# A change to a kernel

A Trainium2 kernel in raw Bass. Each change is traced through the code before it is run; then its result is given, and at the end why.

## The inputs

From the reference program:

~~~python
kernel_name = 'mk_gnn_resnorm_d1_gnn_r8_40db97'
~~~

The reference program's inputs, by name, type and shape:

~~~text
x: float32 [6250, 128]
src: int32 [100000]
dst: int32 [100000]
edge_type_8: int32 [100000]
node_type_8: int32 [6250]
L0_gnn_w_comp_k: float32 [8, 4]
L0_gnn_w_basis_k: float32 [4, 16384]
L0_gnn_w_comp_q: float32 [8, 4]
L0_gnn_w_basis_q: float32 [4, 16384]
L0_gnn_w_comp_v: float32 [8, 4]
L0_gnn_w_basis_v: float32 [4, 16384]
L0_gnn_w_comp_a: float32 [8, 4]
L0_gnn_w_basis_a: float32 [4, 16384]
L0_gnn_relation_pri: float32 [8, 8]
L0_gnn_relation_att: float32 [8, 8, 16, 16]
L0_gnn_relation_msg: float32 [8, 8, 16, 16]
L0_gnn_loop_weight: float32 [128, 128]
L0_gnn_bias: float32 [128]
~~~

## The kernel

This version passes the check below. Parts that the changes do not touch are left out, as marked.

~~~python
import concourse.bass as bass
from concourse import mybir
from contextlib import ExitStack
def graph_transformer_layer(
    nc: bass.Bass,
    x: bass.AP,
    src: bass.AP,
    dst: bass.AP,
    edge_type: bass.AP,
    node_type: bass.AP,
    comp_k: bass.AP,
    basis_k: bass.AP,
# ... lines 13 to 22 left out
    bias: bass.AP,
    out: bass.AP,
):
    f32, i32, bf16 = mybir.dt.float32, mybir.dt.int32, mybir.dt.bfloat16
    ALU, ACT, AX = mybir.AluOpType, mybir.ActivationFunctionType, mybir.AxisListType
    P = 128
    N, D = x.shape
    E = src.shape[0]
    T, H, DK, _ = rel_att.shape
    NB = comp_k.shape[1]
# ... lines 33 to 35 left out
    BLOCKS = -(-N // P)
    NP = BLOCKS * P
    CB = 7
    CHUNKS = BLOCKS // CB
    CN = CB * P
    HALF = CN // 2
    assert CHUNKS * CB == BLOCKS and CN % 2 == 0 and HALF <= 512
    G = 32
    NBATCH = G // 4
    IL = 16
    IH = G // IL
    TROWS = 112
    TPR = 7
    TILES = TROWS * TPR
# ... lines 50 to 53 left out
    GROUPS = -(-(TILES + BLOCKS - 1) // G)
    IPR = 7
    ITEMS = P * IPR
    assert GROUPS * G <= ITEMS and GROUPS % 2 == 0
    W = D + H
# ... lines 59 to 62 left out
    WORK = 4 * P + 2 * 4 * P + 2 * 4 * D + WR * 4 * W + 2 * IH * P + 3 * IH * P
# ... lines 64 to 70 left out
    with ctx:
# ... lines 72 to 75 left out
        def sem(name):
            return ctx.enter_context(nc.semaphore(name))
# ... lines 78 to 88 left out
        agg = sb("agg", [P, BLOCKS * W])
# ... lines 90 to 96 left out
        kv = sb("kv", [P, 2 * G * 2 * D])
        onehot = sb("onehot", [P, 2 * G * P])
        work = sb("work", [P, WORK])
        seg = sb("seg", [P, 2 * (IH * P + 1)])
        rows8 = sb("rows8", [1, 3 * H * G])
        end_run = sb("end_run", [1, 2 * H * G + 2])
        end_out = sb("end_out", [1, 2 * H * G])
# ... lines 104 to 106 left out
        idx_now = [sb(f"idx_now{r}", [P, G], i32) for r in range(2)]
# ... lines 108 to 110 left out
            def take(self, n, rows=P):
                self.at += n
                assert self.at <= self.size
                return self.tensor[0:rows, self.at - n:self.at]
# ... lines 115 to 118 left out
        wv = s2.take(WR * 4 * W).rearrange("p (r u w) -> p r u w", r=WR, u=4)
# ... lines 120 to 123 left out
        s1 = Space(kv, 2 * G * 2 * D)
# ... lines 125 to 140 left out
        h1 = Space(onehot, 2 * G * P)
# ... lines 142 to 149 left out
        fc = h1.take(IPR * 6).rearrange("p (k c) -> p k c", k=6)
        ic = h1.take(IPR * 3).bitcast(i32).rearrange("p (k c) -> p k c", k=3)
        pad_rows = h1.take(3 * P, PADT).bitcast(i32)
        coef_q = Space(onehot, 2 * G * P, at=2 * G * P - BLOCKS * NB).take(BLOCKS * NB)
        assert h1.at <= 2 * G * P - BLOCKS * NB
        a0 = Space(agg, BLOCKS * W)
        rows3 = a0.take(TPR * 3 * P)
        pairs.append(rows3[:, 0:2 * TILES])
        s0i = rows3.bitcast(i32)
        tdst = s0i[0:TROWS, 0:TPR * P].rearrange("p (c e) -> p c e", c=TPR)
        irows = s0i.rearrange("p (c k e) -> p c k e", c=IPR, k=3)
        irow = s0i.rearrange("p (c f) -> p c f", c=IPR)
        lanes = a0.take(IPR * P).rearrange("p (c e) -> p c e", c=IPR)
        krow = a0.take(3 * ITEMS, 1).rearrange("p (k i) -> p k i", k=3)
        etf = tfl[:, 0:IPR * P].rearrange("p (c e) -> p c e", c=IPR)
        srcf = pairs[0][:, 0:IPR * P].rearrange("p (c e) -> p c e", c=IPR)
        biasr = neg_lane[:, :].rearrange("p (c e) -> p c e", c=IPR)
        hq = Space(onehot, 2 * G * P - BLOCKS * NB, at=G * P)
        Bq = hq.take(NB * D)
        x_q = [hq.take(CN) for _ in range(2)]
        xTq = hq.take(CN)
        s3 = Space(kv, 2 * G * 2 * D)
        x3 = [s3.take(CN) for _ in range(2)]
        xT3 = [s3.take(CN) for _ in range(2)]
        y = [s3.take(CN) for _ in range(2)]
        yo = s3.take(CN)
        anT = s3.take(2 * NB * P).rearrange("p (r b n) -> p r b n", r=2, b=NB)
        rden = s3.take(CB * H).rearrange("p (c h) -> p c h", c=CB)
        factor = [s3.take(NB * CB * H).rearrange("p (b c h) -> p b c h", b=NB, c=CB) for _ in range(2)]
# ... lines 179 to 184 stand in the diff
        PB = [pb(f"pb{i}") for i in range(8)]
        s_const = sem("s_const")
        s_bases_loaded = sem("s_bases_loaded")
        s_last_weights_loaded = sem("s_last_weights_loaded")
        s_comp_loaded = sem("s_comp_loaded")
        s_relations_loaded = sem("s_relations_loaded")
        s_setup = sem("s_setup")
        s_tile_rows = sem("s_tile_rows")
        s_tile_dst = sem("s_tile_dst")
        s_tile_blocks_out = sem("s_tile_blocks_out")
        s_tile_blocks_in = sem("s_tile_blocks_in")
        s_scan = sem("s_scan")
        s_chain = sem("s_chain")
        s_pair_made = sem("s_pair_made")
        s_column = sem("s_column")
        s_item_rows = sem("s_item_rows")
        s_item_blocks = sem("s_item_blocks")
        s_item_keys = sem("s_item_keys")
        s_item_starts = sem("s_item_starts")
        s_lanes_rows = sem("s_lanes_rows")
        s_stage0 = sem("s_stage0")
        s_items_turned = sem("s_items_turned")
        s_items_copied = sem("s_items_copied")
        s_x_loaded = [sem(f"s_x_loaded{r}") for r in range(2)]
        s_node_types_loaded = [sem(f"s_node_types_loaded{r}") for r in range(2)]
        s_x_turned = sem("s_x_turned")
        s_xT_copied = sem("s_xT_copied")
        s_types = sem("s_types")
# ... lines 213 to 224 left out
        s_x_again = [sem(f"s_x_again{r}") for r in range(2)]
        s_x_again_turned = sem("s_x_again_turned")
        s_x_again_copied = sem("s_x_again_copied")
        s_q_product = sem("s_q_product")
        s_q_first = sem("s_q_first")
        s_q_terms = sem("s_q_terms")
        s_indices = [sem(f"s_indices{r}") for r in range(2)]
        s_segments = [sem(f"s_segments{r}") for r in range(2)]
        s_gathered = [[sem(f"s_gathered{r}_{b}") for b in range(NBATCH)] for r in range(2)]
        s_squares = sem("s_squares")
        s_one_hot = sem("s_one_hot")
        s_one_hot_turned = sem("s_one_hot_turned")
        s_spread_copied = sem("s_spread_copied")
        s_edge_queries = sem("s_edge_queries")
        s_products = sem("s_products")
        s_scores = sem("s_scores")
        s_scores_turned = sem("s_scores_turned")
        s_ends_turned = sem("s_ends_turned")
        s_carried_turned = sem("s_carried_turned")
        s_tops_turned = sem("s_tops_turned")
        s_rise_placed = sem("s_rise_placed")
        s_carry_terms = sem("s_carry_terms")
        s_maxima = sem("s_maxima")
        s_weights = sem("s_weights")
        s_rise = sem("s_rise")
        s_rescaled = sem("s_rescaled")
        s_weighted = sem("s_weighted")
        s_item_sums = sem("s_item_sums")
# ... lines 253 to 260 stand in the diff
        s_products_copied = sem("s_products_copied")
        s_block_multiplied = sem("s_block_multiplied")
        s_layer_out = sem("s_layer_out")
        s_residual = sem("s_residual")
        s_stats = sem("s_stats")
# ... lines 266 to 271 stand in the diff
        TERMS = 2 * NB
        XU = ((0, 4), (4, CB))
        def slot_uses(slot):
            return len(range(slot, BLOCKS, SLOTS))
        def copied(n):
            return n * RG + (RG if n < BLOCKS - 1 else 2)
        def stage_of(n, g):
            return stage[:, n % SLOTS, :, :].rearrange("p t (k q c) -> p k t q c", k=2, q=RG)[:, :, :, g, :]
        def bank_of(g):
            return PB[4 + g][:, :].rearrange("p (k t c) -> p k t c", k=2, t=T)
        TILES_AT, STARTS_AT, BIAS_AT, QUERIES_AT = 4, 8, 24, BLOCKS - 4
        COLUMNS_AT = [12, 13, 15, 16, 18, 19, 20]
        ITEMS_AT = [34, 35, 37, 38]
        ITEM_TURNS = [(0, 0, 4), (0, 4, IPR), (1, 0, 4), (1, 4, IPR)]
        MX_SCAN, MX_CARRY, MX_TOP, MX_DIFF, MX = 2, 12, 17, 18, 20
        V3 = 3
        XAT = 3
# ... lines 289 to 295 stand in the diff
        QBANK = [4, 5, 6, 7, 0, 1, 3]
        QGROUPS = [(0, 2), (2, 4), (4, CB)]
        mark = {}
        def weights_of(b):
            return PB[1][:, b % 2 * 4 * H:(b % 2 + 1) * 4 * H].rearrange("p (u h) -> p u h", u=4)
        def known(g):
            return isinstance(g, int)
        def after(engine, s, base, per, k):
            if known(base) and base * per + k <= 0:
                return
            engine.wait_ge(s, base * per + k)
        def hold(engine):
            engine.wait_ge(s_const, 8)
        def hold_apart(engine):
            engine.sem_inc(s_hold, 1)
        @block.vector
        def _(dve):
            n = [0]
            def did(ins, name=None):
                n[0] += 1
                ins.then_inc(s_setup, 1)
                if name:
                    mark[name] = n[0]
                dve.wait_ge(s_setup, n[0])
            v = nc.vector
            did(v.memset(comp, 0.0), "comp_zero")
            did(v.memset(att, 0.0))
            did(v.memset(msg, 0.0), "rel_zero")
            for r in range(2):
# ... lines 325 to 341 left out
            def terms(n):
# ... lines 343 to 345 left out
                for b in range(NB):
                    if b % 2 == 0:
                        dve.wait_ge(s_projected, n * 2 + b // 2 + 1)
                    for kind in range(2):
# ... lines 350 to 352 left out
                        if b == 0:
                            v.tensor_scalar(o, of, c, None, ALU.mult).then_inc(s_terms, 1)
                        else:
                            dve.wait_ge(s_terms, n * TERMS + 2 * (b - 1) + kind + 1)
                            v.scalar_tensor_tensor(o, of, c, o, ALU.mult, ALU.add).then_inc(s_terms, 1)
            def scale_relations():
                dve.wait_ge(s_relations_loaded, 16 * 3 * H)
                a3 = att.rearrange("p (t d) -> p t d", t=T)
                did(v.scalar_tensor_tensor(a3, a3, SCALE, pri.unsqueeze(2).broadcast_to([P, T, RW]),
                                           ALU.mult, ALU.mult), "att")
# ... lines 363 to 382 left out
            def items():
# ... lines 384 to 389 left out
                did(v.tensor_scalar(fc[:, 5, :], fc[:, 1, :], float(P), None, ALU.mult), "item_block")
            def bias_terms():
# ... lines 392 to 398 left out
                for k in range(3):
                    did(v.tensor_copy(bias3[32 * k:32 * k + 32, :], bias_p[32 * k:32 * k + 32, k, :]), "bias")
# ... lines 401 to 444 left out
            def combine(ch):
                for c0, c1 in QGROUPS:
                    for b in range(1, NB):
                        for c in range(c0, c1):
                            if b == 1:
                                dve.wait_ge(s_q_first, ch * CB + c + 1)
                            else:
                                dve.wait_ge(s_q_terms, (ch * CB + c0) * (NB - 1) + (b - 2) * (c1 - c0) + c - c0 + 1)
                            o = q_all[:, bass.ds((ch * CB + c) * D, D)]
                            v.scalar_tensor_tensor(o, PB[QBANK[c]][:, b * D:(b + 1) * D],
                                                   coef_q[:, bass.ds((ch * CB + c) * NB + b, 1)], o,
                                                   ALU.mult, ALU.add).then_inc(s_q_terms, 1)
            combine(0)
            with dve.Fori(1, CHUNKS) as ch:
                combine(ch)
            def rows_of(par, b):
                o = (par * G + b * 4) * 2 * D
                return kv[:, o:o + 4 * 2 * D].rearrange("p (u f) -> p u f", u=4)
            def products(g, par, use, b):
                dve.wait_ge(s_gathered[par][b], use * 64 + 64)
                dve.wait_ge(s_edge_queries, g * NBATCH + b + 1)
                v.tensor_tensor(prod[:, b % 2, :, :], rows_of(par, b)[:, :, 0:D],
                                PB[2 + b % 2][:, :].rearrange("p (u d) -> p u d", u=4), ALU.mult)\
# ... lines 468 to 478 left out
            HG = H * G
# ... lines 480 to 484 left out
            def maxima(g, par, use):
# ... lines 486 to 502 left out
                def carried():
# ... lines 504 to 507 left out
                    step(v.memset(r8[:, 2, :, G - 1:G], -BIG))
# ... lines 509 to 538 left out
                def differences():
# ... lines 540 to 544 left out
                    v.tensor_copy(run_out, ahead[:, G - 1::G])
                    step(v.tensor_scalar(delta, delta, carries[0:1, bass.ds(g * G, 1)], None, ALU.mult))
                    assert k[0] == MX
                return scans, carried, tops, differences
            def weigh(g, par, b):
# ... lines 550 to 552 left out
                v.tensor_tensor(w[:, :, 0:D].rearrange("p u (h k) -> p u h k", h=H),
                                rows.rearrange("p u (h k) -> p u h k", h=H),
                                weights_of(b).unsqueeze(3).broadcast_to([P, 4, H, DK]), ALU.mult)\
                    .then_inc(s_weighted, 1)
            def blocks_of(g, i, count):
                return nc.values_load_multi_w_load_instructions(
                    iblk[0:1, bass.ds(g * G + i, count)], engines=(dve.engine,), min_val=0,
                    max_val=BLOCKS - 1, skip_runtime_bounds_check_because="clamped when written")[1]
            def rescale(g):
                (blk,) = blocks_of(g, 0, 1)
                a = agg[:, bass.ds(blk * W, W)]
                dve.wait_ge(s_rise, g + 1)
                after(dve, s_added, g, G, 0)
                v.tensor_tensor(a[:, 0:D].rearrange("p (h k) -> p h k", h=H),
                                a[:, 0:D].rearrange("p (h k) -> p h k", h=H),
                                rise[:, :].unsqueeze(2).broadcast_to([P, H, DK]), ALU.mult)\
                    .then_inc(s_rescaled, 1)
                v.tensor_tensor(a[:, D:W], a[:, D:W], rise[:, :], ALU.mult).then_inc(s_rescaled, 1)
                dve.wait_ge(s_rescaled, g * 2 + 2)
            def adding(g, halves, banks=SBANKS):
# ... lines 573 to 576 left out
                def add(i):
                    if i % 2 == 0:
                        dve.wait_ge(s_item_sums, g * 2 * NBATCH + i // 2 + 1)
                    after(dve, s_added, g, G, i)
                    a = agg[:, bass.ds(blks[i - first] * W, W)]
                    v.tensor_tensor(a, a, PB[banks[i // 2 % len(banks)]][:, (i % 2) * 256:(i % 2) * 256 + W],
                                    ALU.add).then_inc(s_added, 1)
# ... lines 584 to 626 left out
                            extra[1]()
                            merge(adds, [my_scores])
                        else:
                            merge(adds, [mine] + extra + [my_scores])
            dve.wait_ge(s_stage0, STAGE0)
            group(0, 0, 0, 0)
            group(1, 1, 0, 1)
            with dve.Fori(1, GROUPS // 2) as it:
                group(it * 2, 0, it, 2)
                group(it * 2 + 1, 1, it, 2)
            g = GROUPS - 1
            late = adding(g - 1, ADDS[0] + ADDS[1])
            for k, steps in enumerate(maxima(g, 1, GROUPS // 2 - 1)):
                late[2 * k]()
                late[2 * k + 1]()
                steps()
            late[8]()
            late[9]()
            weigh(g, 1, 0)
            rescale(g)
            weigh(g, 1, 1)
            for b in range(NBATCH):
                merge(adding(g, range(2 * b, 2 * b + 2), LAST_SBANKS), [lambda: weigh(g, 1, b + 2)] if b + 2 < NBATCH else [])
            dve.wait_ge(s_added, GROUPS * G)
            v.memset(eps, EPS)
            def chained(ins, s, base, k):
                ins.then_inc(s, 1)
                dve.wait_ge(s, base + k)
            def products3(ch, par):
# ... lines 656 to 672 stand in the diff
                    dve.wait_ge(s_layer_out, ch * 2 + h + 1)
                    v.scalar_tensor_tensor(y[par][:, c0 * D:c1 * D], PB[4 + 2 * par + h][:, 0:(c1 - c0) * D],
                                           0.0, x3[par][:, c0 * D:c1 * D], ALU.max, ALU.add)\
                        .then_inc(s_residual, 1)
                    dve.wait_ge(s_residual, ch * 2 + h + 1)
                    for c in range(c0, c1):
                        v.bn_stats(stats[:, c, :], y[par][:, c * D:(c + 1) * D]).then_inc(s_stats, 1)
                dve.wait_ge(s_stats, ch * CB + CB)
                after(dve, s_normalised, ch, CB, 0)
# ... lines 682 to 693 stand in the diff
            def stage3(ch, par, first=False, final=False):
                if not final:
                    products3(ch + 1, 1 - par)
                if not first:
                    normalise(ch - 1, 1 - par)
                residual(ch, par)
            products3(0, 0)
            stage3(0, 0, first=True)
            stage3(1, 1)
            with dve.Fori(1, CHUNKS // 2) as it:
# ... lines 704 to 710 stand in the diff
                after(sp, s_x_turned, ch - 1, 2, 0)
                rest = N - (CHUNKS - 1) * CN - (CB - 1) * P if ch == CHUNKS - 1 else P
                xi = x_in[ch % 2].rearrange("p (c d) -> p c d", c=CB)
                sp.dma_start(xi[:, 0:CB - 1, :],
                             x[ch * CN:ch * CN + (CB - 1) * P, :].rearrange("(c p) d -> p c d", p=P))\
                    .then_inc(s_x_loaded[ch % 2], 16)
                sp.dma_start(xi[0:rest, CB - 1, :], x[ch * CN + (CB - 1) * P:ch * CN + (CB - 1) * P + rest, :])\
                    .then_inc(s_x_loaded[ch % 2], 16)
            def types_chunk(ch):
                if ch < 2:
                    sp.wait_ge(s_setup, mark[f"types_zero{ch}"])
                after(sp, s_types, ch - 1, 1, 0)
                many = N - (CHUNKS - 1) * CN if ch == CHUNKS - 1 else CN
                for k in range(3):
                    sp.dma_start(ntype[ch % 2][32 * k:32 * k + T, 0:many],
                                 node_type[ch * CN:ch * CN + many].rearrange("(a n) -> a n", a=1)
                                 .broadcast_to([T, many])).then_inc(s_node_types_loaded[ch % 2], 16)
            x_chunk(0)
            sp.wait_ge(s_setup, mark["comp_zero"])
            for k in range(3):
                for j, w in ((2, comp_a), (3, comp_q)):
                    sp.dma_start(comp[32 * k:32 * k + T, j * NB:(j + 1) * NB], w).then_inc(s_comp_loaded, 16)
            types_chunk(0)
            for kind, w in enumerate((basis_k, basis_v)):
                sp.dma_start(Bkv[:, :, kind, :], w.rearrange("b (i o) -> i b o", o=D)).then_inc(s_bases_loaded, 16)
            sp.wait_ge(s_setup, mark["rel_zero"])
            for h in range(H):
                r = slice(h * DK, (h + 1) * DK)
                c = h * DK % RW
                sp.dma_start(msg.rearrange("p (t d) -> p t d", t=T)[r, :, c:c + DK],
# ... lines 741 to 743 left out
            def x_again(ch, par):
                after(sp, s_x_again_turned, ch - 1, CB, 0)
                hold(sp)
                rest = N - (CHUNKS - 1) * CN - (CB - 1) * P if known(ch) and ch == CHUNKS - 1 else P
                xi = x_q[par].rearrange("p (c d) -> p c d", c=CB)
                sp.dma_start(xi[:, 0:CB - 1, :],
                             x[bass.ds(ch * CN, (CB - 1) * P), :].rearrange("(c p) d -> p c d", p=P))\
                    .then_inc(s_x_again[par], 16)
                sp.dma_start(xi[0:rest, CB - 1, :], x[bass.ds(ch * CN + (CB - 1) * P, rest), :])\
                    .then_inc(s_x_again[par], 16)
            def indices(g, par):
                after(sp, s_scores, g - 2, NBATCH, NBATCH)
                hold(sp)
                sp.dma_start(idx_now[par][:, :], rows_idx[:, bass.ds(g * G, G)]).then_inc(s_indices[par], 16)
            def segments(g, par):
# ... lines 759 to 762 left out
                for i in range(IH):
                    sp.dma_start(seg3[:, i, :], item_bias[bass.ds(g * G + i * IL, IL), :]
                                 .rearrange("(a l) e -> a l e", a=1).broadcast_to([H, IL, P]))\
# ... lines 766 to 790 left out
            with sp.Fori(1, CHUNKS // 2) as it:
                x_again(it * 2, 0)
                x_again(it * 2 + 1, 1)
            x_again(CHUNKS - 1, 0)
            with sp.Fori(1, GROUPS // 2) as it:
                indices(it * 2, 0)
                segments(it * 2, 0)
                indices(it * 2 + 1, 1)
                segments(it * 2 + 1, 1)
            sp.wait_ge(s_weighted, (GROUPS - 1) * NBATCH)
            whole = BLOCKS - 1
            rest = N - whole * P
            def load(ch, par):
                after(sp, s_residual, ch - 1, 2, 0)
                hold(sp)
                last = known(ch) and ch == CHUNKS - 1
                n = CB - 1 if last else CB
                xc = x3[par].rearrange("p (c d) -> p c d", c=CB)
                sp.dma_start(xc[:, 0:n, :],
                             x[bass.ds(ch * CN, n * P), :].rearrange("(c p) d -> p c d", p=P))\
# ... lines 811 to 813 left out
            def store(ch):
                sp.wait_ge(s_normalised, ch * CB + CB)
                hold(sp)
                last = known(ch) and ch == CHUNKS - 1
                n = CB - 1 if last else CB
                oc = yo.rearrange("p (c d) -> p c d", c=CB)
                sp.dma_start(out[bass.ds(ch * CN, n * P), :].rearrange("(c p) d -> p c d", p=P),
                             oc[:, 0:n, :]).then_inc(s_stored, 16)
                if last:
                    sp.dma_start(out[whole * P:N, :], oc[0:rest, n, :]).then_inc(s_stored, 16)
# ... lines 824 to 826 left out
            with sp.Fori(0, CHUNKS // 2 - 1) as it:
                load(it * 2 + 2, 0)
                store(it * 2)
                load(it * 2 + 3, 1)
                store(it * 2 + 1)
# ... lines 832 to 834 left out
            sp.wait_ge(s_stored, 16 * (CHUNKS + 1))
        @block.gpsimd
        def _(pool):
# ... lines 838 to 874 left out
            for k in range(3):
                pool.dma_start(bias_in[32 * k:32 * k + 1, :], bias.rearrange("(a d) -> a d", a=1))\
# ... lines 877 to 881 left out
            pool.dma_start(tfl, tile_blocks.rearrange("(a k) t -> a (k t)", a=1).broadcast_to([P, 2 * TILES]))\
# ... lines 883 to 889 left out
            for k in range(IPR):
# ... lines 891 to 894 left out
                g_.tensor_tensor(pair[:, TILES:2 * TILES], pair[:, 0:TILES], tgap, ALU.mult)\
# ... lines 896 to 914 left out
            did(g_.tensor_scalar(biasr, biasr, 0.0, -BIG, ALU.is_gt, ALU.mult))
            pool.dma_start(item_bias.rearrange("(p c) e -> p c e", c=IPR), biasr).then_inc(s_item_starts, 16)
            for k in range(IPR):
                did(g_.tensor_scalar(lanes[:, k, :], lanes[:, k, :], -1.0, fc[:, 5, k:k + 1],
                                     ALU.mult, ALU.add))
            did(g_.tensor_copy(srcf, irows[:, :, 1, :]))
            did(g_.tensor_copy(etf, irows[:, :, 2, :]))
            did(g_.tensor_scalar(srcf, srcf, float(T), None, ALU.mult))
# ... lines 923 to 933 left out
            did(g_.tensor_tensor(carries[:, 1:], carries[:, 1:], it_[:, 1:], ALU.mult))
            did(g_.tensor_tensor(it_, if_, il_, ALU.subtract))
            did(g_.tensor_scalar(it_, it_, 0.0, None, ALU.is_equal))
            did(g_.tensor_tensor(if_, it_, carries[:, :], ALU.mult))
            did(g_.memset(il_[:, last:], 0.0))
            did(g_.tensor_tensor(il_[:, 0:last], it_[:, 0:last], carries[:, 1:], ALU.mult))
            for k, a in enumerate((if_, carries[:, :], il_)):
                did(g_.tensor_scalar(car[:, k, :], a, -1.0, BIG, ALU.add, ALU.mult))
            g_.memset(end_run[:, :], 0.0).then_inc(s_stage0, 1)
            g_.memset(run_top[:, :], 0.0).then_inc(s_stage0, 1)
            for r in range(2):
                g_.memset(seg[:, (r + 1) * (IH * P + 1) - 1:(r + 1) * (IH * P + 1)], -BIG)\
                    .then_inc(s_stage0, 1)
            pool.wait_ge(s_items_turned, 2 * IPR)
            g_.memset(agg[:, :], 0.0).then_inc(s_stage0, 1)
            for r in range(SLOTS):
                pool.wait_ge(s_table_stored[r], 16 * slot_uses(r))
            def gather(g, par, use):
                after(pool, s_indices[par], use, 16, 16)
                for b in range(NBATCH):
                    after(pool, s_weighted, g - 2, NBATCH, b + 1)
                    hold_apart(pool)
                    for u in range(4):
                        i = b * 4 + u
                        o = (par * G + i) * 2 * D
                        pool.indirect_dma_start(
                            out=kv[:, o:o + 2 * D], out_offset=None, in_=table,
                            in_offset=bass.IndirectOffsetOnAxis(ap=idx_now[par][:, i:i + 1], axis=0))\
                            .then_inc(s_gathered[par][b], 16)
            gather(0, 0, 0)
            gather(1, 1, 0)
# ... lines 965 to 986 stand in the diff
            act.wait_ge(s_setup, mark["comp_zero"])
            for k in range(3):
                for j, w in enumerate((comp_k, comp_v)):
                    act.dma_start(comp[32 * k:32 * k + T, j * NB:(j + 1) * NB], w).then_inc(s_comp_loaded, 16)
            act.wait_ge(s_setup, mark["rel_zero"])
            for h in range(H):
                r = slice(h * DK, (h + 1) * DK)
                c = h * DK % RW
                act.dma_start(att.rearrange("p (t d) -> p t d", t=T)[r, :, c:c + DK],
                              rel_att[:, h, :, :].rearrange("t i j -> i t j")).then_inc(s_relations_loaded, 16)
                with nc.allow_non_contiguous_dma(reason="64 priorities"):
                    act.dma_start(pri[r, :], rel_pri[:, h:h + 1].rearrange("t a -> a t").broadcast_to([DK, T]))\
                        .then_inc(s_relations_loaded, 16)
            def copy_x(ch, u):
                c0, c1 = XU[u]
                act.wait_ge(s_x_turned, ch * 2 + u + 1)
                after(act, s_projected, (ch - 1) * CB + c1, 2, 0)
                a_.activation(xT[:, c0 * P:c1 * P], PB[0][:, 0:(c1 - c0) * P], ACT.Copy).then_inc(s_xT_copied, 1)
            def copy_coefs(ch):
                act.wait_ge(s_coef_product, ch + 1)
                each = (PB[7] if ch == 0 else PB[0])[:, 0:CB * 4 * NB].rearrange("p (c j) -> p c j", c=CB)
                for o, j0, j1 in ((coef_kv, 0, 2 * NB), (ca, 2 * NB, 3 * NB), (coef_q, 3 * NB, 4 * NB)):
                    w = (j1 - j0) * CB
                    cp = a_.activation(o[:, ch * w:(ch + 1) * w].rearrange("p (c j) -> p c j", c=CB),
                                       each[:, :, j0:j1], ACT.Copy)
                cp.then_inc(s_coef_copied, 1)
            def copy_kvT(n):
                act.wait_ge(s_kv_turned, n + 1)
                after(act, s_table_product, n - 1, RG, 0)
                a_.activation(kvT[:, n % 2, :, :].rearrange("p k n -> p (k n)"), PB[1][:, 0:2 * P], ACT.Copy)\
                    .then_inc(s_kvT_copied, 1)
            def copy_table(n, g):
                act.wait_ge(s_table_product, n * RG + g + 1)
                after(act, s_table_stored[n % SLOTS], n // SLOTS, 16, 0)
                a_.activation(stage_of(n, g), bank_of(g), ACT.Copy).then_inc(s_table_copied, 1)
# ... lines 1022 to 1038 left out
            def copy_again(ch, u):
                c0, c1 = 4 * u, min(4 * u + 4, CB)
                act.wait_ge(s_x_again_turned, ch * CB + c1)
                after(act, s_q_product, ch - 1, CB, c1)
                a_.activation(xTq[:, c0 * P:c1 * P], PB[2][:, 0:(c1 - c0) * P], ACT.Copy)\
                    .then_inc(s_x_again_copied, 1)
            def query_first(ch, final=False):
                for c in range(CB):
                    act.wait_ge(s_q_product, ch * CB + c + 1)
                    hold(act)
                    a_.activation(q_all[:, bass.ds((ch * CB + c) * D, D)], PB[QBANK[c]][:, 0:D], ACT.Copy,
                                  scale=coef_q[:, bass.ds((ch * CB + c) * NB, 1)]).then_inc(s_q_first, 1)
                    if not final and c in (3, CB - 1):
                        copy_again(ch + 1, c // 4)
            def first_hot(b):
                after(act, s_one_hot, b, 1, 0)
                hold(act)
                for u in range(4):
                    square = a_.activation(sq[:, u, :], lane[:, :], ACT.Square,
                                           bias=neg_lane[:, bass.ds(b * 4 + u, 1)])
# ... lines 1059 to 1061 left out
                a_.activation(onehot[:, bass.ds(b * (4 * P), 4 * P)], sq[:, :, :].rearrange("p u e -> p (u e)"),
                              ACT.Relu, bias=1.0, scale=-1.0).then_inc(s_one_hot, 1)
# ... lines 1064 to 1072 left out
            with act.Fori(1, CHUNKS - 1) as ch:
# ... lines 1074 to 1078 left out
            def one_hot(g, par, b):
                after(act, s_one_hot, g, NBATCH, b)
                hold(act)
                for u in range(4):
                    square = a_.activation(sq[:, u, :], lane[:, :], ACT.Square,
                                           bias=neg_lane[:, bass.ds(g * G + b * 4 + u, 1)])
# ... lines 1085 to 1087 left out
                o = (par * G + b * 4) * P
                a_.activation(onehot[:, o:o + 4 * P], sq[:, :, :].rearrange("p u e -> p (u e)"), ACT.Relu,
                              bias=1.0, scale=-1.0).then_inc(s_one_hot, 1)
            def evacuate(g, b):
                act.wait_ge(s_one_hot_turned, g * NBATCH + b + 1)
                after(act, s_edge_queries, g, NBATCH, b - 1)
                a_.activation(spread[:, b % 2, :, :].rearrange("p u e -> p (u e)"), PB[0][:, :], ACT.Copy)\
                    .then_inc(s_spread_copied, 1)
            def carry_terms(g):
                after(act, s_maxima, g - 1, MX, MX_CARRY)
                hold(act)
                for k in range(3):
                    a_.activation(rows8[:, k * H * G:(k + 1) * H * G].rearrange("p (h i) -> p h i", h=H),
                                  car[:, k, bass.ds(g * G, G)].unsqueeze(1).broadcast_to([1, H, G]),
                                  ACT.Copy).then_inc(s_carry_terms, 1)
            def exponentials(g, b):
# ... lines 1104 to 1113 left out
                a_.activation(weights_of(b), d, ACT.Exp)
                a_.activation(wv[:, b % WR, :, D:W], d, ACT.Exp).then_inc(s_weights, 1)
            def rise_exp(g):
                act.wait_ge(s_rise_placed, g + 1)
                after(act, s_rescaled, g, 2, 0)
                a_.activation(rise[:, :], PB[7][:, 8:8 + H], ACT.Exp).then_inc(s_rise, 1)
            def group(g, par, prev, final=False):
                for s in range(NBATCH):
# ... lines 1122 to 1127 left out
                    elif prev:
                        for b in WEIGHS[s]:
                            exponentials(g - 1, b)
                    if s + 2 < NBATCH:
                        evacuate(g, s + 2)
                    elif not final:
                        evacuate(g + 1, s + 2 - NBATCH)
                    if s + 3 < NBATCH:
                        if not (known(g) and g == 0):
                            one_hot(g, par, s + 3)
                    elif not final:
                        one_hot(g + 1, 1 - par, s + 3 - NBATCH)
            act.wait_ge(s_q_terms, BLOCKS * (NB - 1))
            for b in range(2):
                evacuate(0, b)
            group(0, 0, False)
            group(1, 1, True)
            with act.Fori(1, GROUPS // 2 - 1) as it:
                group(it * 2, 0, True)
                group(it * 2 + 1, 1, True)
            group(GROUPS - 2, 0, True)
            group(GROUPS - 1, 1, True, final=True)
            carry_terms(GROUPS - 1)
            def copy_x3(ch, par):
                for u, (c0, c1) in enumerate(((0, 4), (4, CB))):
                    act.wait_ge(s_x3_turned, ch * CB + c1)
                    after(act, s_layer_out, ch - 1, 2, 0)
                    a_.activation(xT3[par][:, c0 * P:c1 * P], PB[2 + u][:, 0:(c1 - c0) * P], ACT.Copy)\
                        .then_inc(s_xT3_copied, 1)
# ... lines 1157 to 1165 stand in the diff
                k = (par * CB + c) % 2
                a_.activation(anT[:, k, :, :].rearrange("p b n -> p (b n)"), PB[k][:, :], ACT.Copy)\
                    .then_inc(s_products_copied, 1)
            def deviation(ch):
                act.wait_ge(s_mean_var, ch * CB + CB)
                a_.activation(rstd, mv[:, :, 1], ACT.Sqrt, bias=eps[:, 0:1]).then_inc(s_deviation, 1)
            def stage3(ch, par, first=False, final=False):
                for c in range(1, CB):
                    copy_products(ch, par, c)
                    if c == 3 and not first:
                        deviation(ch - 1)
                    if c == XAT + 1 and not final:
                        copy_x3(ch + 1, 1 - par)
                if not final:
                    copy_products(ch + 1, 1 - par, 0)
            copy_products(0, 0, 0)
            stage3(0, 0, first=True)
            stage3(1, 1)
            with act.Fori(1, CHUNKS // 2) as it:
                stage3(it * 2, 0)
# ... lines 1186 to 1191 stand in the diff
            def turn_x(ch, u):
                if u == 0:
                    pe.wait_ge(s_x_loaded[ch % 2], ch // 2 * 32 + 32)
                bank_free()
                c0, c1 = XU[u]
                for c in range(c0, c1):
                    mm = t_.transpose(PB[0][:, (c - c0) * P:(c - c0 + 1) * P], x_in[ch % 2][:, c * D:(c + 1) * D],
                                      ident[:, :])
                mm.then_inc(s_x_turned, 1)
                bank0.append((s_xT_copied, ch * 2 + u + 1))
            def coefficients(ch):
                pe.wait_ge(s_types, ch + 1)
                if ch > 0:
                    bank_free()
                bank = PB[7] if ch == 0 else PB[0]
                for c in range(CB):
                    mm = t_.matmul(bank[:, c * 4 * NB:(c + 1) * 4 * NB], is_type[ch % 2][:, c * P:(c + 1) * P],
                                   comp_s, start=True, stop=True)
                mm.then_inc(s_coef_product, 1)
                if ch > 0:
                    bank0.append((s_coef_copied, ch + 1))
            def turn_items(i):
                a, k0, k1 = ITEM_TURNS[i]
                if i == 0:
                    pe.wait_ge(s_lanes_rows, 1)
                bank_free()
                for k in range(k0, k1):
                    t_.transpose(PB[0][:, (k - k0) * P:(k - k0 + 1) * P], (lanes, srcf)[a][:, k, :],
                                 ident[:, :]).then_inc(s_items_turned, 1)
# ... lines 1221 to 1283 left out
            def query_products(ch, par, use_next=None):
                for c in range(CB):
                    if c % 4 == 0:
                        pe.wait_ge(s_x_again_copied, ch * 2 + c // 4 + 1)
                    done = min(c1 for _, c1 in QGROUPS if c1 > c)
# ... lines 1289 to 1302 left out
            with pe.Fori(1, CHUNKS // 2) as it:
                query_products(it * 2, 0, it)
                query_products(it * 2 + 1, 1, it + 1)
# ... lines 1306 to 1309 left out
            HG = H * G
            def turn(g, par, b):
                pe.wait_ge(s_one_hot, g * NBATCH + b + 1)
                after(pe, s_spread_copied, g, NBATCH, b)
                for u in range(4):
                    o = (par * G + b * 4 + u) * P
                    mm = t_.transpose(PB[0][:, u * P:(u + 1) * P], onehot[:, o:o + P], ident[:, :])
                mm.then_inc(s_one_hot_turned, 1)
            def queries(g, b):
                blks = nc.values_load_multi_w_load_instructions(
                    iblk[0:1, bass.ds(g * G + b * 4, 4)], engines=(pe.engine,), min_val=0,
# ... lines 1321 to 1323 left out
                for u in range(4):
                    mm = t_.matmul(PB[2 + b % 2][:, u * D:(u + 1) * D], spread[:, b % 2, u, :],
                                   q_all[:, bass.ds(blks[u] * D, D)], start=True, stop=True)
# ... lines 1327 to 1355 left out
            def place_rise(g, par):
                pe.wait_ge(s_maxima, g * MX + MX)
                t_.matmul(PB[7][:, 8:8 + H], onehot[0:1, par * G * P:par * G * P + P],
                          run_top[:, 2 * H:3 * H], start=True, stop=True).then_inc(s_rise_placed, 1)
            def sums(g, par, k, banks=SBANKS):
                b, h = k // 2, k % 2
                pe.wait_ge(s_weighted, g * NBATCH + b + 1)
                after(pe, s_added, g, G, min(2 * (k - len(banks)) + 2, 2 * (k - 2) + 2))
                for u in range(2):
                    o = (par * G + 2 * k + u) * P
                    mm = t_.matmul(PB[banks[k % len(banks)]][:, u * 256:u * 256 + W], onehot[:, o:o + P],
# ... lines 1367 to 1396 left out
                        turn_tops(gp)
                    for k in halves[1:]:
                        sums(*whose, k)
            turn(0, 0, 0)
            turn(0, 0, 1)
            queries(0, 0)
            def turn_x3(ch, par, use):
                last = known(ch) and ch == CHUNKS - 1
                pe.wait_ge(s_x3_loaded[par], (use + (2 if last else 1)) * 16)
                after(pe, s_xT3_copied, ch, 2, 0)
                for c in range(CB):
                    t_.transpose(PB[2 + c // 4][:, c % 4 * P:(c % 4 + 1) * P],
                                 x3[par][:, c * D:(c + 1) * D], ident[:, :]).then_inc(s_x3_turned, 1)
            group(0, 0, 0)
            group(1, 1, 1)
            with pe.Fori(1, GROUPS // 2 - 1) as it:
                group(it * 2, 0, 2)
                group(it * 2 + 1, 1, 2)
            group(GROUPS - 2, 0, 2)
            group(GROUPS - 1, 1, 2, final=True)
            g = GROUPS - 1
            turn_scores(g, 1)
            sums(g - 1, 0, 12)
            turn_ends(g)
            sums(g - 1, 0, 13)
            turn_carried(g)
            sums(g - 1, 0, 14)
            turn_tops(g)
# ... lines 1425 to 1437 stand in the diff
                                      anb[par][:, b, c * D:(c + 1) * D], ident[:, :])
                mm.then_inc(s_products_turned, 1)
            def stage3(ch, par, use_next=None):
                for c in range(CB):
                    if c + 1 < CB:
                        turn_products(ch, par, c + 1)
                    elif use_next is not None:
                        turn_products(ch + 1, 1 - par, 0)
                    if c % 4 == 0:
                        pe.wait_ge(s_xT3_copied, ch * 2 + c // 4 + 1)
                        after(pe, s_residual, ch - 1, 2, 0)
                    pe.wait_ge(s_products_copied, ch * CB + c + 1)
                    o = PB[4 + 2 * par + c // 4][:, c % 4 * D:(c % 4 + 1) * D]
                    for b in range(NB):
                        mm = t_.matmul(o, anT[:, (par * CB + c) % 2, b, :], Ba[:, b, :],
                                       start=(b == 0), stop=False)
                    mm.then_inc(s_block_multiplied, 1)
                    t_.matmul(o, xT3[par][:, c * P:(c + 1) * P], Wl[:, :], start=False, stop=False)
                    mm = t_.matmul(o, ones3, bias3, start=False, stop=True)
                    if c in (3, CB - 1):
                        mm.then_inc(s_layer_out, 1)
                    if c == XAT and use_next is not None:
                        turn_x3(ch + 1, 1 - par, use_next)
            turn_products(0, 0, 0)
            pe.wait_ge(s_last_weights_loaded, 16 * 5)
            pe.wait_ge(s_setup, mark["bias"])
            stage3(0, 0, 0)
            stage3(1, 1, 1)
            with pe.Fori(1, CHUNKS // 2 - 1) as it:
                stage3(it * 2, 0, it)
                stage3(it * 2 + 1, 1, it + 1)
# ... lines 1469 to 1492 left out
~~~

## The check

Each version is built for the chip and then run in the instruction-level simulator with its race detector on. The run must end, and the outputs must be finite and agree with the reference within bounds. A version can fail by a data race, a semaphore race, a deadlock, NaN or inf, wrong values, a read of memory that it has not written, or a refusal by the build. The simulator fills memory that was never written with NaN and refuses most reads of bytes that still belong to an earlier tile.

## Change 1, to the kernel above

~~~diff
--- before.py
+++ after.py
@@ -179,6 +179,7 @@
         stats = s3.take(CB * 6).rearrange("p (c k) -> p c k", c=CB)
         mv = s3.take(CB * 2).rearrange("p (c k) -> p c k", c=CB)
         rstd = s3.take(CB)
+        shift = s3.take(CB)
         eps = s3.take(1)
         h3 = Space(onehot, 2 * G * P)
         anb = [h3.take(NB * CN).rearrange("p (b n) -> p b n", b=NB) for _ in range(2)]
@@ -253,8 +254,7 @@
         s_added = sem("s_added")
         s_x3_loaded = [sem(f"s_x3_loaded{r}") for r in range(2)]
         s_factors = sem("s_factors")
-        s_products_dve = sem("s_products_dve")
-        s_products_pool = sem("s_products_pool")
+        s_products_made = sem("s_products_made")
         s_x3_turned = sem("s_x3_turned")
         s_xT3_copied = sem("s_xT3_copied")
         s_products_turned = sem("s_products_turned")
@@ -266,6 +266,7 @@
         s_mean_var = sem("s_mean_var")
         s_deviation = sem("s_deviation")
         s_inverse_deviation = sem("s_inverse_deviation")
+        s_shift = sem("s_shift")
         s_normalised = sem("s_normalised")
         s_stored = sem("s_stored")
         block = ctx.enter_context(nc.Block())
@@ -289,7 +290,9 @@
         SUMS = [[12, 13], [14, 15]] + [[2 * k, 2 * k + 1] for k in range(6)]
         ADDS = [[11, 12], [13, 14, 15], [0]] + [[2 * k - 1, 2 * k] for k in range(1, 6)]
         SBANKS = [4, 5]
-        LAST_SBANKS = [4, 5, 0]
+        LAST_SBANKS = [4, 5, 0, 2, 3]
+        FIRST_PART = 3
+        SPLIT = 4
         WEIGHS = [[], [], [0, 1], [2], [3], [4], [5, 6], [7]]
         wave_of = {b: (w[0], w[-1]) for w in WEIGHS for b in w}
         STAGE0 = 5
@@ -656,17 +659,18 @@
                 ag = agg[:, bass.ds(ch * (CB * W), CB * W)].rearrange("p (c w) -> p c w", c=CB)
                 chained(v.tensor_scalar(rden, ag[:, :, D:W], 1e-30, None, ALU.max), s_factors, ch * V3, 1)
                 chained(v.reciprocal(rden, rden), s_factors, ch * V3, 2)
-                after(dve, s_products_pool, ch - 1, 2, 0)
                 cab = ca[:, bass.ds(ch * (CB * NB), CB * NB)].rearrange("p (c b) -> p b c", b=NB)
                 chained(v.tensor_tensor(factor[par], rden.unsqueeze(1).broadcast_to([P, NB, CB, H]),
                                         cab.unsqueeze(3).broadcast_to([P, NB, CB, H]), ALU.mult),
                         s_factors, ch * V3, V3)
                 after(dve, s_products_turned, ch - 1, CB, 0)
-                for b in range(2):
-                    v.tensor_tensor(anb[par][:, b, :].rearrange("p (c h k) -> p c h k", c=CB, h=H),
-                                    ag[:, :, 0:D].rearrange("p c (h k) -> p c h k", h=H),
-                                    factor[par][:, b].unsqueeze(3).broadcast_to([P, CB, H, DK]),
-                                    ALU.mult).then_inc(s_products_dve, 1)
+                for c0, c1 in ((0, FIRST_PART), (FIRST_PART, CB)) if known(ch) and ch == 0 else ((0, CB),):
+                    for b in range(NB):
+                        pr = v.tensor_tensor(anb[par][:, b, c0 * D:c1 * D].rearrange("p (c h k) -> p c h k", c=c1 - c0, h=H),
+                                             ag[:, c0:c1, 0:D].rearrange("p c (h k) -> p c h k", h=H),
+                                             factor[par][:, b, c0:c1].unsqueeze(3).broadcast_to([P, c1 - c0, H, DK]),
+                                             ALU.mult)
+                    pr.then_inc(s_products_made, 1)
             def residual(ch, par):
                 after(dve, s_normalised, ch - 1, CB, 0)
                 for h, (c0, c1) in enumerate(((0, 4), (4, CB))):
@@ -682,12 +686,14 @@
                 hold_apart(dve)
                 for c in range(CB):
                     v.bn_aggr(mv[:, c, :], stats[:, c, :]).then_inc(s_mean_var, 1)
-            def normalise(ch, par):
+            def normalise(ch, par, cs=range(CB)):
                 dve.wait_ge(s_deviation, ch + 1)
                 v.reciprocal(rstd, rstd).then_inc(s_inverse_deviation, 1)
                 dve.wait_ge(s_inverse_deviation, ch + 1)
+                if len(cs) < CB:
+                    v.scalar_tensor_tensor(shift, mv[:, :, 0], -1.0, rstd, ALU.mult, ALU.mult).then_inc(s_shift, 1)
                 after(dve, s_stored, ch, 16, 0)
-                for c in range(CB):
+                for c in cs:
                     v.tensor_scalar(yo[:, c * D:(c + 1) * D], y[par][:, c * D:(c + 1) * D],
                                     mv[:, c, 0:1], rstd[:, c:c + 1], ALU.subtract, ALU.mult)\
                         .then_inc(s_normalised, 1)
@@ -704,7 +710,7 @@
                 stage3(it * 2, 0)
                 stage3(it * 2 + 1, 1)
             stage3(CHUNKS - 1, 0, final=True)
-            normalise(CHUNKS - 1, 0)
+            normalise(CHUNKS - 1, 0, range(SPLIT))
         @block.sync
         def _(sp):
             def x_chunk(ch):
@@ -965,22 +971,6 @@
             with pool.Fori(1, GROUPS // 2) as it:
                 gather(it * 2, 0, it)
                 gather(it * 2 + 1, 1, it)
-            def products3(ch, par):
-                pool.wait_ge(s_factors, ch * V3 + V3)
-                after(pool, s_products_turned, ch - 1, CB, 0)
-                hold_apart(pool)
-                ag = agg[:, bass.ds(ch * (CB * W), CB * W)].rearrange("p (c w) -> p c w", c=CB)
-                for b in range(2, NB):
-                    g_.tensor_tensor(anb[par][:, b, :].rearrange("p (c h k) -> p c h k", c=CB, h=H),
-                                     ag[:, :, 0:D].rearrange("p c (h k) -> p c h k", h=H),
-                                     factor[par][:, b].unsqueeze(3).broadcast_to([P, CB, H, DK]),
-                                     ALU.mult).then_inc(s_products_pool, 1)
-            products3(0, 0)
-            products3(1, 1)
-            with pool.Fori(1, CHUNKS // 2) as it:
-                products3(it * 2, 0)
-                products3(it * 2 + 1, 1)
-            products3(CHUNKS - 1, 0)
         @block.scalar
         def _(act):
             a_ = nc.scalar
@@ -1157,9 +1147,9 @@
             exponentials(GROUPS - 1, 0)
             exponentials(GROUPS - 1, 1)
             rise_exp(GROUPS - 1)
-            copy_x3(0, 0)
             for b in range(2, NBATCH):
                 exponentials(GROUPS - 1, b)
+            copy_x3(0, 0)
             def copy_products(ch, par, c):
                 act.wait_ge(s_products_turned, ch * CB + c + 1)
                 after(act, s_block_multiplied, ch, CB, c - 1)
@@ -1186,6 +1176,11 @@
                 stage3(it * 2 + 1, 1)
             stage3(CHUNKS - 1, 0, final=True)
             deviation(CHUNKS - 1)
+            act.wait_ge(s_shift, 1)
+            act.wait_ge(s_stored, (CHUNKS - 1) * 16)
+            for c in range(SPLIT, CB):
+                a_.activation(yo[:, c * D:(c + 1) * D], y[0][:, c * D:(c + 1) * D], ACT.Identity,
+                              bias=shift[:, c:c + 1], scale=rstd[:, c:c + 1]).then_inc(s_normalised, 1)
         @block.tensor
         def _(pe):
             t_ = nc.tensor
@@ -1425,13 +1420,15 @@
             sums(g - 1, 0, 15)
             place_rise(g, 1)
             pe.wait_ge(s_products, GROUPS * NBATCH)
-            turn_x3(0, 0, 0)
             for k in range(2 * NBATCH):
                 sums(g, 1, k, LAST_SBANKS)
+            pe.wait_ge(s_added, GROUPS * G)
+            turn_x3(0, 0, 0)
             def turn_products(ch, par, c):
                 if c == 0:
-                    pe.wait_ge(s_products_dve, ch * 2 + 2)
-                    pe.wait_ge(s_products_pool, ch * 2 + 2)
+                    pe.wait_ge(s_products_made, 1 if known(ch) and ch == 0 else ch + 2)
+                if known(ch) and ch == 0 and c == FIRST_PART:
+                    pe.wait_ge(s_products_made, 2)
                 after(pe, s_products_copied, ch, CB, c - 1)
                 for b in range(NB):
                     mm = t_.transpose(PB[(par * CB + c) % 2][:, b * P:(b + 1) * P],
~~~

### Trace

1. The hunks, in order.
- New `shift = s3.take(CB)` inside `kv`, between `rstd` and `eps`.
- `s_products_dve` and `s_products_pool` become one `s_products_made`.
- New semaphore `s_shift`.
- `LAST_SBANKS` grows to `[4, 5, 0, 2, 3]`; `FIRST_PART = 3`, `SPLIT = 4`.
- DVE `products3`: drops the wait on `s_products_pool`, makes all `NB` products of `anb[par]`, in two parts for chunk 0.
- `normalise` takes `cs`, and writes `shift` when `len(cs) < CB`.
- The last `normalise` covers columns 0 to 3.
- The Pool `products3` block goes.
- ACT `copy_x3(0, 0)` moves after the last `exponentials`.
- ACT normalises columns 4 to 6 of the last chunk into `yo`.
- PE `turn_x3(0, 0, 0)` moves after the last `sums`, behind `s_added`.
- PE `turn_products` waits on `s_products_made`.

2. Space. `shift` adds 7 floats and moves `eps` by 28 bytes. `eps` is set by `v.memset(eps, EPS)` after `s_added >= GROUPS * G`, under its own name. The growth is small. One semaphore goes and one comes in net count.

3. Counts of `s_products_made`. Chunk 0 increments twice (values 1, 2). Chunk 1 gives 3, chunk ch gives ch + 2. PE waits for 1 at ch = 0, c = 0; for 2 at c = 3; for ch + 2 otherwise. `turn_products(0, 0, 1)` and `(0, 0, 2)` read columns below 3·D, covered by value 1. In PE `stage3(0, 0, 0)`, `ch + 1` is the integer 1, wait 3. Inside `Fori`, ch is never 0, so both conditions fail. The values agree. One engine alone increments.

4. One increment for four writes. Is `anb[par][:, 0..2]` complete when only the b = 3 instruction increments? The Trainium skill, PSUM — Partial Sum Buffer, states that the VectorE queue is strict FIFO and that an increment attached to an engine instruction fires on its completion; its warning concerns a trailing nop, which is not used here. The four writes are disjoint in b and read only `ag` and `factor`, the latter behind `chained(..., V3)`. The increment sits on the last datapath instruction.

5. Removed with the Pool block: its waits on `s_factors` and `s_products_turned`, its increment `hold_apart(pool)`, PE's wait on `s_products_pool`, and DVE's wait on `s_products_pool`. That last one kept `factor[par]` from being rewritten under Pool's reads. Now DVE reads `factor[par]` at chunk ch − 2 and rewrites it at ch. Between lie `chained` waits on `s_factors` and, in `residual(ch - 2)`, a wait on `s_layer_out`, which PE raises only after passing `s_products_made >= ch`. The rewrite is ordered. `anb[par]` reuse keeps `after(dve, s_products_turned, ch - 1, CB, 0)`. `hold_apart` increments `s_hold`; no printed line waits on it (`hold` waits on `s_const`).

6. Last group banks. `NBATCH = 8`, so k runs 0 to 15 and both sides index `k % 5` (DVE: `i // 2 % len(banks)`). PE waits `s_added >= g*G + min(2(k-5)+2, 2(k-2)+2) = g*G + 2k - 8`.
- k = 0, bank 4: waits gG − 8. k = 1, bank 5: gG − 6.
- k = 2, bank 0: gG − 4. k = 3, bank 2; k = 4, bank 3: gG.
- k = 5, bank 4: gG + 2, both adds of k = 0 done. k = 15, bank 4: gG + 22, adds of k = 10 done.
Reuse inside the group is covered.

7. The boundary with group g − 1. With two banks, `sums(g - 1, 0, 14)` wrote bank 4 and `sums(g - 1, 0, 15)` bank 5; their adds are items 28, 29 and 30, 31 of g − 1. Bank 4 is free at gG − 2, bank 5 at gG. The wait of gG − 8 does not reach that. With three banks k = 0 waited gG − 4 and k = 1 gG − 2, also short, so another line must order it in the passing code. That line is `pe.wait_ge(s_weighted, g * NBATCH + b + 1)`. On DVE, `late` holds halves 11 to 15, ten adds, `late[0]` to `late[9]`, all issued before `weigh(g, 1, 0)`.

8. Does that edge still hold formally? `add(i)` begins with `after(dve, s_added, g, G, i)`, so `late[9]` (i = 31) waits for (g−1)G + 31: items up to 30 complete, bank 4 is free by semaphore. `weigh(g, 1, 0)` increments `s_weighted` later, so k = 0 on bank 4 is ordered after adds 28, 29. k = 1 writes bank 5 and has b = 0, waiting for the same increment. Add 30 is covered by that wait. Add 31 precedes `weigh(g, 1, 0)` on the same FIFO queue, and the increment fires on completion of the later instruction, the argument of step 4. Neither the old gG − 2 nor the new gG − 6 covered adds 30 and 31, so the change removes no needed edge.

9. New banks 2 and 3. Their last earlier readers are DVE `products`, on `PB[2 + b % 2]`; `pe.wait_ge(s_products, GROUPS * NBATCH)` stands before the loop. Their next writer is `turn_x3(0, 0, 0)`, now behind `s_added >= GROUPS * G`, all adds done. Each sum matmul's flags are left out; the lines are unchanged and the columns 0 and 256 fit one bank as before.

10. Deadlock from the moves? Sums need `weigh`, which needs ACT `exponentials` b = 2 to 7. Had `copy_x3(0, 0)` stayed before them, it would wait on `s_x3_turned`, raised only after all adds. It has moved after them, so no cycle forms. Then PE runs `turn_x3`, `turn_products(0, 0, 0)`; ACT runs `copy_x3`, `copy_products(0, 0, 0)`; DVE `products3(0, 0)` needs only `s_added`. Bank 0, written by `turn_products(0, 0, 0)`, is free behind the same wait. DVE adds of half k wait `s_item_sums`, and PE's waits on `s_added` in the last group's `sums` are looser than before.

11. `shift`. Written after `s_inverse_deviation >= CHUNKS`, so `rstd` is inverted. `mv[:, :, 0]` was written by `bn_aggr`; ACT waited on `s_mean_var` before `deviation`, and DVE waited on `s_deviation`. Shapes are [P, 7], all SBUF from partition 0. ACT reads after `s_shift >= 1`, which also orders it after the reciprocal of `rstd`.

12. ACT normalisation. `y·rstd + (−mean·rstd)` equals `(y − mean)·rstd`. `y[0]` matches `normalise(CHUNKS - 1, 0, ...)`; its `residual` precedes `s_stats`, `s_mean_var`. The Trainium skill, ScalarE: Activation LUTs, lists identity among the functions in every set and allows per-partition pointer scale and bias. `yo` reuse: `s_stored >= (CHUNKS - 1) * 16` equals DVE's wait, all earlier stores; the last store cannot add early, since it waits on `s_normalised`.

13. `s_normalised` now has two incrementers. DVE gives 4, ACT 3, total CHUNKS·7, the value `store(CHUNKS - 1)` waits for. Could ACT's increments meet an earlier wait, (CHUNKS − 1)·7? They follow `s_shift`, after DVE passed `after(dve, s_normalised, ch, CB, 0)` in the last `residual`, and follow `s_stored`, which proves SP passed its wait in `store(CHUNKS - 2)`. Only the full total is awaited afterwards. The column ranges of `yo` are disjoint.

14. Weighing. No certain fault appears. The riskiest new accesses are the sums into banks 2 and 3, closed by the wait on `s_products` before and `s_added >= GROUPS * G` after, and the loosened wait at k = 0, closed by `s_weighted` behind `late[9]`. The version should pass.

Verdict before the run: it passes the check (chance of passing: 82 in 100).

### Result

The version passed the check. It also gave the right result on a Trainium2 chip.

## Why change 1 passed

A near version deadlocked:

~~~text
DeadlockException: Deadlock detected!
simulate(): machine quiescent with 8 timeline(s) still parked — deadlock:
  Core 0: PE waits for DVE, DVE waits for ACT, ACT waits for PE.
  The program has branches, so an instruction said to be still to come may never run.
  Core 0: PE is stuck at I-11907 (EventSemaphore, just before kernel.py:1361): s_weighted (Sem188) is 202 and must be >= 203. DVE I-3245 (TensorTensor, kernel.py:556) would add 1, but DVE is stuck at it; 5 more instructions would add to it.
[cut]
~~~

From that version to this one:

~~~diff
--- before.py
+++ after.py
@@ -1148,7 +1148,7 @@
             exponentials(GROUPS - 1, 1)
             rise_exp(GROUPS - 1)
-            copy_x3(0, 0)
             for b in range(2, NBATCH):
                 exponentials(GROUPS - 1, b)
+            copy_x3(0, 0)
             def copy_products(ch, par, c):
                 act.wait_ge(s_products_turned, ch * CB + c + 1)
~~~

The change holds where it could most easily have closed a cycle: the order of `turn_x3(0, 0, 0)` on PE and `copy_x3(0, 0)` on ACT. With `LAST_SBANKS = [4, 5, 0, 2, 3]` the last sums use banks 2 and 3, which `turn_x3` also writes. So `turn_x3` now stands behind `pe.wait_ge(s_added, GROUPS * G)`, and `s_x3_turned` rises only after every sum and add. The rule comes from the code: each engine blocks at its waits in program order, so nothing that the sums need may stand behind a wait on `s_x3_turned`.

The near version left `copy_x3(0, 0)` ahead of `exponentials(GROUPS - 1, b)` for b = 2 to 7. The message fits. PE at I-11907 wants `s_weighted` 203 = g·8 + b + 1. That gives g = 25, b = 2, so k = 4, the first sum that needs `exponentials` b = 2. DVE's I-3245, the `tensor_tensor` that would give that increment and so `weigh(g, 1, 2)`, waits for ACT, and the 5 further increments match b = 3 to 7. ACT waits for PE. The message is cut before it says where, but the value 202 means `weigh(g, 1, 1)` is done, and `rescale(g)` before it waited for `rise_exp`; ACT's next wait is the one on `s_x3_turned` in `copy_x3(0, 0)`. Placing `copy_x3(0, 0)` after that loop breaks the cycle. In the original kernel `turn_x3(0, 0, 0)` preceded the sums, so the early copy was met. The near version on a chip: not run.

The trace in hindsight. Step 10 decided it and named the cycle that the near version shows. Three are loose. Step 2, "One semaphore goes and one comes in net count", holds as a net figure only: two go (`s_products_dve`, `s_products_pool`) and two come (`s_products_made`, `s_shift`). Step 8, "removes no needed edge", is true but skips k = 2, bank 0: the old wait was gG + 0; the new one is gG − 4. No order is lost there: k = 2 waits for `weigh(g, 1, 1)`, which follows `rescale(g)` and its `after(dve, s_added, g, G, 0)`. Step 6 lists k = 3 with k = 4 under gG; by its own formula k = 3 waits gG − 2. Step 9 never checked bank 0's earlier use. Step 7 rests on the left-out lines of `adding`, step 10 on the left-out waits in `weigh` and `exponentials`, step 9 on left-out matmul flags, step 5 on unseen uses of `s_hold`. The simulator pass raises no race on the loosened waits or on the single increment of step 4, and the chip run gave right values.

To carry over. When a producer is moved later on one engine's queue, find the wait on its semaphore on the consuming engine and check that nothing queued behind that wait is needed before the producer's new place. When a bank list grows, recount the reuse wait for every k, old value against new.
